# A change to a kernel

A Trainium2 kernel in raw Bass. Each change is traced through the code before it is run; then its result is given, and at the end why.

## The inputs

From the reference program:

~~~python
kernel_name = 'mk_lm_tower_d1_tok_ids1024_r4_f59bf0'
~~~

The reference program's inputs, by name, type and shape:

~~~text
x: int32 [16, 128]
L0_tok_base_weight: float32 [256, 8000]
L0_tok_lora_A: float32 [8000, 16]
L0_tok_lora_B: float32 [16, 256]
L0_attn_Wq: float32 [256, 256]
L0_attn_Wk: float32 [256, 256]
L0_attn_Wv: float32 [256, 512]
L0_attn_Wg: float32 [256, 512]
L0_attn_gk_w1: float32 [256, 16]
L0_attn_gk_w2: float32 [16, 256]
L0_attn_gk_b2: float32 [256]
L0_attn_g_norm_w: float32 [128]
L0_attn_Wo: float32 [512, 256]
L0_ffn_w1: float32 [8, 256, 704]
L0_ffn_w3: float32 [8, 256, 704]
L0_ffn_w2: float32 [8, 704, 256]
~~~

## The kernel

This version passes the check below. Parts that the changes do not touch are left out, as marked.

~~~python
import concourse.bass as bass
from concourse import mybir
from contextlib import ExitStack
B, S, D = 16, 128, 256
VOCAB, RANK = 8000, 16
H, DV, CHUNK = 4, 128, 64
DK = D // H
NV = H * DV
GATE_NORM, EPS = 16.0, 1e-5
E, F = 8, 704
P = 128
KT = D // P
TW = D + RANK
NP = B // 2
PT = 2 * S
FC = -(-F // P)
FT = F - (FC - 1) * P
POS = S // E
ET = B * POS
WCOLS = RANK + 2 * D + 2 * NV
WQK = RANK + 2 * D
C13 = KT * 2 * P
T13 = KT * 2 * FT
W13 = (FC - 1) * C13 + T13
RAW = W13 + FC * D
TABLE_LN_EXP, TABLE_SILU = 6, 18
def need(eng, sem, count):
    if isinstance(count, int) and count <= 0:
        return
    eng.wait_ge(sem, count)
def wait_apart(eng, sem, count, passed):
    need(eng, sem, count)
    eng.sem_inc(passed, 1)
def least(count, top):
    return min(count, top) if isinstance(count, int) else count
def layer_kernel(nc, ids, table, w_attn, w_o, lora_b, w2_bias, g_norm, w13, w2_main, w2_tail,
                 scratch, out):
    f32, f32r, i32 = mybir.dt.float32, mybir.dt.float32r, mybir.dt.int32
    ALU, ACT, AX = mybir.AluOpType, mybir.ActivationFunctionType, mybir.AxisListType
    ctx = ExitStack()
    with ctx:
        def sb(name, shape, dt=f32):
            return ctx.enter_context(nc.sbuf_tensor(name, shape, dt))
        def sem(name):
            return ctx.enter_context(nc.semaphore(name))
# ... lines 46 to 63 left out
        G = sb("G", [P, 2, TW])
        Hres = sb("Hres", [P, B, D])
# ... lines 66 to 69 left out
        stats2 = sb("stats2", [P, 2, 6])
        mv2 = sb("mv2", [P, 2, 2])
# ... lines 72 to 74 left out
        x_hi = sb("x_hi", [P, KT, PT], f32r)
        x_lo = sb("x_lo", [P, KT, PT], f32r)
# ... lines 77 to 79 left out
        sg = sb("sg", [P, 2, NV])
# ... lines 81 to 102 left out
        bank = [ctx.enter_context(nc.psum_tensor(f"bank{n}", [P, 512], f32)) for n in range(8)]
        q_ps, k_ps = bank[0], bank[1]
        xt_ps, xt2_ps = bank[3], bank[2]
# ... lines 106 to 111 left out
        g_ps = [bank[7], bank[6]]
# ... lines 113 to 122 left out
        xt_done, xhi_done, xlo_done = sem("xt_done"), sem("xhi_done"), sem("xlo_done")
# ... lines 124 to 127 left out
        v_done, v_copied, g_done, silu_done = sem("v_done"), sem("v_copied"), sem("g_done"), sem("silu_done")
# ... lines 129 to 131 left out
        wo_done, h2_done, h2_stored = sem("wo_done"), sem("h2_done"), sem("h2_stored")
        bn2_done, mv2_done, veps2_done, rstd2_done, xn2_done = (
            sem("bn2_done"), sem("mv2_done"), sem("veps2_done"), sem("rstd2_done"), sem("xn2_done"))
        xt2_done, x2hi_done, x2lo_done = sem("xt2_done"), sem("x2hi_done"), sem("x2lo_done")
        raw_in = [sem(f"raw_in{s}") for s in range(2)]
# ... lines 137 to 142 left out
        stored = [sem(f"stored{s}") for s in range(2)]
        dve_passed, pool_passed = sem("dve_passed"), sem("pool_passed")
        block = ctx.enter_context(nc.Block())
        def steps(eng, step):
            for i in (-1, 0, 1):
                step(i)
            with eng.Fori(2, NP - 1) as i:
                step(i)
            for i in (NP - 1, NP, NP + 1):
                step(i)
        def on(j):
            return not isinstance(j, int) or 0 <= j < NP
        def experts(eng, expert):
            expert(0, 0)
            expert(1, 1)
            with eng.Fori(1, E // 2) as pair:
                for s in range(2):
                    expert(pair * 2 + s, s)
        def chunk13(c):
            return (c * C13, C13 if c < FC - 1 else T13)
        def chunk2(c):
            return (W13 + c * D, D)
        def rows2(c):
            return P if c < FC - 1 else FT
        def first_chunk(i):
            return not isinstance(i, int) or 0 <= i - 2 < FC
        def first13(c):
            a, n = chunk13(c) if isinstance(c, int) else (c * C13, C13)
            return slice(a, a + n) if isinstance(c, int) else bass.ds(a, n)
        def first2(c):
            rows = slice(0, rows2(c) if isinstance(c, int) else P)
            return rows, slice(W13 + c * D, W13 + (c + 1) * D) if isinstance(c, int) else bass.ds(c * D + W13, D)
        def raw_count(e, s):
            return (e // 2 + 1) * 48 if isinstance(e, int) else (e - s) * 24 + 48
        def x2_view(x2, j):
            return x2[:, :].rearrange("p (e kt i j) -> p kt e i j", e=E, kt=2 * KT, i=POS)[:, :, :, :, bass.ds(j, 1)].rearrange(
                "p kt e i j -> p kt e (i j)")
        def xt2_src():
            return xt2_ps[:, :].rearrange("p (kt e i) -> p kt e i", kt=2 * KT, e=E)
        @block.sync
        def _(sp):
            sp.dma_start(ids_raw[:, :], ids).then_inc(ids_in, 16)
            wa_raw = raw[1][:, 0:KT * WCOLS].rearrange("p (k n) -> p k n", k=KT)
            wa_dram = w_attn.rearrange("(k p) n -> p k n", p=P)
            sp.dma_start(wa_raw[:, :, 0:WQK], wa_dram[:, :, 0:WQK]).then_inc(wa_in, 16)
            sp.dma_start(loraB_sb[:, :], lora_b).then_inc(gates_in, 16)
            sp.dma_start(w2b_sb[:, :], w2_bias).then_inc(gates_in, 16)
            sp.dma_start(gn_sb[:, :], g_norm).then_inc(gn_in, 16)
            for t in range(2):
                sp.wait_ge(gathered[t], 16)
            sp.dma_start(wa_raw[:, :, WQK:WCOLS], wa_dram[:, :, WQK:WCOLS]).then_inc(wa_rest_in, 16)
            sp.dma_start(raw[1][:, KT * WCOLS:KT * WCOLS + H * D].rearrange("p (h n) -> p h n", h=H),
                         w_o.rearrange("(h p) n -> p h n", p=P)).then_inc(wo_in, 16)
            def load_expert(e, s):
                sp.dma_start(raw[s][:, 0:W13], w13[e, :, :]).then_inc(raw_in[s], 16)
                sp.dma_start(raw[s][:, W13:W13 + (FC - 1) * D], w2_main[e, :, :]).then_inc(raw_in[s], 16)
                sp.dma_start(raw[s][0:FT, W13 + (FC - 1) * D:RAW], w2_tail[e, :, :]).then_inc(raw_in[s], 16)
# ... lines 200 to 202 left out
            def store_h2(j):
                sp.wait_ge(h2_done, j + 1)
                sp.dma_start(scratch[:, :, bass.ds(j, 1), :].rearrange("t p j d -> p t (j d)"),
                             Hres[:, bass.ds(j * 2, 2), :]).then_inc(h2_stored, 16)
            with sp.Fori(0, NP) as j:
                store_h2(j)
            sp.wait_ge(h2_stored, 16 * NP)
            def load_residual(e, s):
                sp.dma_start(h_res[:, s, :].rearrange("p (t d) -> p t d", t=2),
                             scratch[:, bass.ds(e * POS, POS), :, :].rearrange("t i j d -> (i j) t d")
                             ).then_inc(res_in[s], 16)
            def store_out(e, s):
                sp.wait_ge(y_done, e + 1)
                sp.dma_start(out[e, :, :] if isinstance(e, int) else
                             out[bass.ds(e, 1), :, :].rearrange("e p n -> p (e n)"),
                             y_out[:, s, :]).then_inc(stored[s], 16)
            sp.wait_ge(x2lo_done, NP)
            load_residual(0, 0)
            load_residual(1, 1)
            def expert(e, s, last=False):
                if not last:
                    sp.wait_ge(w13_lo_done, (e + 1) * FC)
                    sp.wait_ge(w2_lo_done, (e + 1) * FC)
                    if isinstance(e, int):
                        load_expert(e + 2, s)
                    else:
                        sp.dma_start(raw[s][:, 0:W13], w13[bass.ds(e + 2, 1), :, :].rearrange("e p n -> p (e n)")).then_inc(raw_in[s], 16)
                        sp.dma_start(raw[s][:, W13:W13 + (FC - 1) * D], w2_main[bass.ds(e + 2, 1), :, :].rearrange("e p n -> p (e n)")).then_inc(raw_in[s], 16)
                        sp.dma_start(raw[s][0:FT, W13 + (FC - 1) * D:RAW], w2_tail[bass.ds(e + 2, 1), :, :].rearrange("e p n -> p (e n)")).then_inc(raw_in[s], 16)
                store_out(e, s)
                if not last:
                    load_residual(e + 2, s)
# ... lines 235 to 242 left out
        def _(pool):
            def select(n, tile, op, fill, base, step, channel):
                pool.wait_ge(consts, n)
                nc.gpsimd.affine_select(out=tile, in_=tile, compare_op=op, fill=fill, base=base,
                                        pattern=[[step, P]], channel_multiplier=channel).then_inc(consts, 1)
# ... lines 248 to 253 left out
            def gather(j):
                if on(j):
                    for t in range(2):
                        need(pool, gathered[t], 16 * j)
                    nc.gpsimd.tensor_copy(ids_now[:, :], ids_ok[:, bass.ds(j * 2, 2)]).then_inc(ids_sel, 1)
                    need(pool, h_done, j)
                    need(pool, lt_done, j)
                    wait_apart(pool, ids_sel, j + 1, pool_passed)
                    for t in range(2):
                        nc.gpsimd.indirect_dma_start(
                            G[:, t, :], None, table,
                            bass.IndirectOffsetOnAxis(ap=ids_now[:, t:t + 1], axis=0)).then_inc(gathered[t], 16)
            def split_first(c):
                cols = first13(c)
                pool.wait_ge(w13_hi_done, c + 1)
                nc.gpsimd.tensor_tensor(e_lo[:, cols], raw[0][:, cols],
                                        e_hi[:, cols].bitcast(f32), ALU.subtract).then_inc(w13_lo_done, 1)
            def step(i):
                if on(i - 2):
                    j = i - 2
                    need(pool, rstd2_done, j)
                    wait_apart(pool, mv2_done, j + 1, pool_passed)
                    nc.gpsimd.tensor_scalar(veps2[:, :], mv2[:, :, 1], 1.0, EPS, ALU.mult, ALU.add).then_inc(veps2_done, 1)
                    pool.wait_ge(veps2_done, j + 1)
                    need(pool, xn2_done, j)
                    nc.gpsimd.tensor_tensor(rstd2[:, :], veps2[:, :], minus_half[:, 0:2], ALU.pow).then_inc(rstd2_done, 1)
                if on(i + 1):
                    j = i + 1
                    need(pool, rstd_done, j)
                    wait_apart(pool, mv_done, j + 1, pool_passed)
                    nc.gpsimd.tensor_scalar(veps[:, :], mv[:, :, 1], 1.0, EPS, ALU.mult, ALU.add).then_inc(veps_done, 1)
                    pool.wait_ge(veps_done, j + 1)
                    need(pool, xn_done, j)
                    nc.gpsimd.tensor_tensor(rstd[:, :], veps[:, :], minus_half[:, 0:2], ALU.pow).then_inc(rstd_done, 1)
                    if not on(i - 1):
                        gather(j + 1)
                if on(i - 1):
                    j = i - 1
                    for t in range(2):
                        need(pool, rr_done, 2 * j + t - 1)
                        wait_apart(pool, ss_done, 2 * j + t + 1, pool_passed)
                        nc.gpsimd.tensor_scalar(ms[:, t, :], ss[:, t, :], 1.0 / DV, EPS, ALU.mult, ALU.add).then_inc(ms_done, 1)
                        pool.wait_ge(ms_done, 2 * j + t + 1)
                        need(pool, og_done, 2 * j + t - 1)
                        nc.gpsimd.tensor_tensor(rr[:, t, :], ms[:, t, :], minus_half[:, 0:H], ALU.pow).then_inc(rr_done, 1)
                        if t == 0 and on(i + 1):
                            gather(i + 2)
                if first_chunk(i):
                    split_first(i - 2)
            gather(0)
            for i in (-1, 0, 1):
                step(i)
            with pool.Fori(2, NP - 2) as i:
                step(i)
            for i in (NP - 2, NP - 1, NP, NP + 1):
                step(i)
            def expert(e, s):
                for c in range(FC):
                    a, n = chunk13(c)
                    pool.wait_ge(w13_hi_done, (e + 1) * FC + c + 1)
                    nc.gpsimd.tensor_tensor(e_lo[:, a:a + n], raw[1 - s][:, a:a + n],
                                            e_hi[:, a:a + n].bitcast(f32), ALU.subtract).then_inc(w13_lo_done, 1)
            with pool.Fori(0, E // 2 - 1) as pair:
                for s in range(2):
                    expert(pair * 2 + s, s)
            expert(E - 2, 0)
        @block.scalar
        def _(act):
            def copy(dst, src):
                return nc.scalar.activation(dst, src, ACT.Copy)
            def table_set(n):
                act.add_instruction(mybir.InstLoadActFuncSet(
                    name=nc.get_next_instruction_name(), engine=mybir.EngineType.Activation, act_func_set_id=n))
            table_set(TABLE_LN_EXP)
            wa_raw = raw[1][:, 0:KT * WCOLS].rearrange("p (k n) -> p k n", k=KT)
            act.wait_ge(wa_in, 16)
            copy(wa_hi[:, :, 0:WQK], wa_raw[:, :, 0:WQK]).then_inc(wa_hi_done, 1)
            def step(i):
                en, fw, bk, cc = i + 1, i, i - 1, i - 2
                if on(fw):
                    j = fw
                    act.wait_ge(xt_done, j + 1)
                    need(act, v_done, 2 * j)
                    copy(x_hi[:, :, :].rearrange("p k n -> p (k n)"), xt_ps[:, :]).then_inc(xhi_done, 1)
                if isinstance(i, int) and i == 0:
                    act.wait_ge(wa_rest_in, 16)
                    copy(wa_hi[:, :, WQK:], wa_raw[:, :, WQK:]).then_inc(wa_hi_done, 1)
                if on(fw):
                    j = fw
# ... lines 343 to 351 left out
                if first_chunk(i):
                    c = i - 2
                    act.wait_ge(raw_in[0], 48)
                    copy(e_hi[:, first13(c)], raw[0][:, first13(c)]).then_inc(w13_hi_done, 1)
                    rows, cols = first2(c)
                    copy(e_hi[rows, cols], raw[0][rows, cols]).then_inc(w2_hi_done, 1)
                def square(t):
                    j = bk
                    act.wait_ge(pv_done, 2 * j + t + 1)
                    need(act, ss_done, 2 * j + t)
                    nc.scalar.activation(sq[:, :], o_ps[t][:, :], ACT.Square).then_inc(sq_done, 1)
                def o_high(t):
                    j = bk
                    act.wait_ge(ot_done, 2 * j + t + 1)
                    need(act, wo_done, j)
                    copy(o_hi[:, t, :, :].rearrange("p h n -> p (h n)"), o_ps[t][:, :]).then_inc(ohi_done, 1)
                def v_copy(t):
                    j = fw
                    act.wait_ge(v_done, 2 * j + t + 1)
                    need(act, pv_done, 2 * j + t - 1)
                    copy(v_sb[:, t, :], v_ps[:, :]).then_inc(v_copied, 1)
                def silu(t):
                    j = fw
                    act.wait_ge(g_done, 2 * j + t + 1)
                    need(act, og_done, 2 * j + t - 1)
                    nc.scalar.activation(sg[:, t, :], g_ps[t][:, :], ACT.Silu).then_inc(silu_done, 1)
                if on(bk):
                    square(0)
                if on(cc):
                    j = cc
                    act.wait_ge(xt2_done, j + 1)
                    copy(x2_view(x2_hi, j), xt2_src()).then_inc(x2hi_done, 1)
                if on(fw):
                    j = fw
                    act.wait_ge(z_done, j + 1)
                    need(act, gk_done, j)
                    nc.scalar.activation(lsig[:, :], z_ps[:, :], ACT.Abs).then_inc(abs_done, 1)
                    act.wait_ge(abs_done, j + 1)
                    nc.scalar.activation(lsig[:, :], lsig[:, :], ACT.Exp, scale=-1.0).then_inc(exp_done, 1)
                    act.wait_ge(exp_done, j + 1)
                    nc.scalar.activation(lsig[:, :], lsig[:, :], ACT.Ln, bias=1.0).then_inc(ln_done, 1)
                if on(bk):
                    square(1)
                if on(fw):
                    v_copy(0)
                if on(bk):
                    o_high(0)
                if on(fw):
                    j = fw
                    act.wait_ge(cum_done, j + 1)
                    need(act, qg_done, j)
                    nc.scalar.activation(e_pos[:, :, :].rearrange("p k n -> p (k n)"), cum_ps[:, :], ACT.Exp).then_inc(epos_done, 1)
                    need(act, kg_done, j)
                    nc.scalar.activation(e_neg[:, :, :].rearrange("p k n -> p (k n)"), cum_ps[:, :], ACT.Exp, scale=-1.0).then_inc(eneg_done, 1)
                    table_set(TABLE_SILU)
                    silu(0)
                    v_copy(1)
                    silu(1)
                if on(bk):
                    o_high(1)
                if on(fw):
                    table_set(TABLE_LN_EXP)
            for i in (-1, 0, 1):
                step(i)
            with act.Fori(2, NP - 1) as i:
                step(i)
            for i in (NP - 1, NP, NP + 1):
                step(i)
            table_set(TABLE_SILU)
            def w13_high(e, s, c):
                a, n = chunk13(c)
                if c == 0:
                    act.wait_ge(raw_in[1 - s], raw_count(e + 1, 1 - s))
                act.wait_ge(up_done, e * FC + c + 1)
                copy(e_hi[:, a:a + n], raw[1 - s][:, a:a + n]).then_inc(w13_hi_done, 1)
            def w2_high(e, s, c):
                a, n = chunk2(c)
                act.wait_ge(down_done, e * FC + c + 1)
                copy(e_hi[0:rows2(c), a:a + n], raw[1 - s][0:rows2(c), a:a + n]).then_inc(w2_hi_done, 1)
            def expert(e, s, before=True, after=True):
                for c in range(FC):
                    n = e * FC + c
                    r = rows2(c)
                    act.wait_ge(up_done, n + 1)
                    need(act, mul_done, n - 2)
                    w = c % 3 * ET
                    nc.scalar.activation(s_act[0:r, w:w + ET], gu_ps[c % 3][0:r, 0:ET], ACT.Silu).then_inc(act_done, 1)
                    if after:
                        w13_high(e, s, c)
                    if c >= 2 and after:
                        w2_high(e, s, c - 2)
                    if c < 2 and before:
                        w2_high(e - 1, 1 - s, FC - 2 + c)
# ... lines 445 to 452 left out
        def _(dve):
# ... lines 454 to 461 left out
            dve.wait_ge(ids_done, 1)
            nc.vector.tensor_tensor(ids_f[:, :], ids_raw[:, :], ids_f[:, :], ALU.add).then_inc(ids_done, 1)
            dve.wait_ge(ids_done, 2)
            nc.vector.tensor_scalar(ids_ok[:, :], ids_f[:, :], 0.0, float(VOCAB - 1), ALU.max, ALU.min).then_inc(ids_done, 1)
            wa_raw = raw[1][:, 0:KT * WCOLS].rearrange("p (k n) -> p k n", k=KT)
            wo_raw = raw[1][:, KT * WCOLS:KT * WCOLS + H * D]
            wo_hi2 = wo_hi[:, :, :].rearrange("p h n -> p (h n)")
            wo_lo2 = wo_lo[:, :, :].rearrange("p h n -> p (h n)")
            wo_scaled, wo_hi_done = sem("wo_scaled"), sem("wo_hi_done")
            def wa_low(part, cols):
                dve.wait_ge(wa_hi_done, part)
                nc.vector.tensor_tensor(wa_lo[:, :, cols], wa_raw[:, :, cols],
                                        wa_hi[:, :, cols].bitcast(f32), ALU.subtract).then_inc(wa_lo_done, 1)
            wa_low(1, slice(0, WQK))
            def norm(src, j, stats, mv, bn_done, mv_done, rstd_done, xn_done):
                for t in range(2):
                    last = nc.vector.bn_stats(stats[:, t, :], src[:, bass.ds(2 * j + t, 1), :].rearrange("p o d -> p (o d)"))
                last.then_inc(bn_done, 1)
                need(dve, rstd_done, j)
                need(dve, xn_done, j)
                wait_apart(dve, bn_done, j + 1, dve_passed)
                for t in range(2):
                    last = nc.vector.bn_aggr(mv[:, t, :], stats[:, t, :])
                last.then_inc(mv_done, 1)
            def normed(dst, src, j, mv, rstd, xn_done):
                for t in range(2):
                    last = nc.vector.tensor_scalar(
                        dst[:, t, :], src[:, bass.ds(2 * j + t, 1), :].rearrange("p o d -> p (o d)"),
                        mv[:, t, 0:1], rstd[:, t:t + 1], ALU.subtract, ALU.mult)
                last.then_inc(xn_done, 1)
            def step(i):
                en, fw, bk, cc = i + 1, i, i - 1, i - 2
                if on(fw):
                    dve.wait_ge(xhi_done, fw + 1)
                    nc.vector.tensor_tensor(x_lo[:, :, :].rearrange("p k n -> p (k n)"), xt_ps[:, :],
                                            x_hi[:, :, :].rearrange("p k n -> p (k n)").bitcast(f32),
                                            ALU.subtract).then_inc(xlo_done, 1)
                if isinstance(i, int) and i == 0:
                    wa_low(2, slice(WQK, WCOLS))
                if on(cc):
                    j = cc
                    dve.wait_ge(wo_done, j + 1)
                    rows = Hres[:, bass.ds(2 * j, 2), :]
                    nc.vector.tensor_tensor(rows, rows, wo_ps[:, :].rearrange("p (t d) -> p t d", t=2), ALU.add).then_inc(h2_done, 1)
                    need(dve, mv2_done, j)
                    wait_apart(dve, h2_done, j + 1, dve_passed)
                    norm(Hres, j, stats2, mv2, bn2_done, mv2_done, rstd2_done, xn2_done)
                if on(bk):
                    j = bk
                    dve.wait_ge(a_done, j + 1)
                    dve.wait_ge(consts, 9)
                    need(dve, pv_done, 2 * j)
                    for r in range(2):
                        nc.vector.tensor_tensor(
                            am[:, r, :, :, :].rearrange("p a b t -> p (a b) t"),
                            a_ps[r][:, :].rearrange("p (n t) -> p n t", t=P),
                            mask[:, :].unsqueeze(1).broadcast_to([P, 4, P]), ALU.mult).then_inc(am_done, 1)
                if on(cc):
                    j = cc
                    dve.wait_ge(rstd2_done, j + 1)
                    need(dve, xt2_done, j)
                    normed(xn2, Hres, j, mv2, rstd2, xn2_done)
                if on(en):
                    j = en
                    dve.wait_ge(lora_done, j + 1)
                    for t in range(2):
                        dve.wait_ge(gathered[t], 16 * j + 16)
                    nc.vector.tensor_tensor(Hres[:, bass.ds(2 * j, 2), :], G[:, :, 0:D],
                                            lora_ps[:, :].rearrange("p (t d) -> p t d", t=2), ALU.add).then_inc(h_done, 1)
                    need(dve, mv_done, j)
                    wait_apart(dve, h_done, j + 1, dve_passed)
                    norm(Hres, j, stats, mv, bn_done, mv_done, rstd_done, xn_done)
                def sums(t):
                    j = bk
                    dve.wait_ge(sq_done, 2 * j + t + 1)
                    need(dve, ms_done, 2 * j + t - 1)
                    nc.vector.tensor_reduce(ss[:, t, :], sq[:, :].rearrange("p (h n) -> p h n", h=H), AX.X,
                                            ALU.add).then_inc(ss_done, 1)
                def gated(t):
                    j = bk
                    dve.wait_ge(rr_done, 2 * j + t + 1)
                    dve.wait_ge(silu_done, 2 * j + t + 1)
                    need(dve, ot_done, 2 * j + t - 1)
                    for h in range(H):
                        cols = slice(h * DV, (h + 1) * DV)
                        last = nc.vector.scalar_tensor_tensor(og[:, t, cols], o_ps[t][:, cols], rr[:, t, h:h + 1],
                                                              sg[:, t, cols], ALU.mult, ALU.mult)
                    last.then_inc(og_done, 1)
                def o_low(t):
                    j = bk
                    dve.wait_ge(ohi_done, 2 * j + t + 1)
                    nc.vector.tensor_tensor(o_lo[:, t, :, :].rearrange("p h n -> p (h n)"), o_ps[t][:, :],
                                            o_hi[:, t, :, :].rearrange("p h n -> p (h n)").bitcast(f32),
                                            ALU.subtract).then_inc(olo_done, 1)
                if on(cc):
                    j = cc
                    dve.wait_ge(x2hi_done, j + 1)
                    nc.vector.tensor_tensor(x2_view(x2_lo, j), xt2_src(), x2_view(x2_hi, j).bitcast(f32),
                                            ALU.subtract).then_inc(x2lo_done, 1)
                if on(bk):
                    sums(0)
                if on(fw):
# ... lines 564 to 566 left out
                    nc.vector.scalar_tensor_tensor(gk[:, :, :].rearrange("p a b -> p (a b)"), z_ps[:, :], 0.0,
                                                   lsig[:, :], ALU.min, ALU.subtract).then_inc(gk_done, 1)
                if first_chunk(i):
                    c = i - 2
                    rows, cols = first2(c)
                    dve.wait_ge(w2_hi_done, c + 1)
                    nc.vector.tensor_tensor(e_lo[rows, cols], raw[0][rows, cols], e_hi[rows, cols].bitcast(f32),
                                            ALU.subtract).then_inc(w2_lo_done, 1)
                if on(en):
                    j = en
# ... lines 577 to 597 left out
                if isinstance(i, int) and i == 0:
# ... lines 599 to 603 left out
                    dve.wait_ge(wo_hi_done, 1)
                    nc.vector.tensor_tensor(wo_lo2, wo_raw, wo_hi2.bitcast(f32), ALU.subtract).then_inc(wa_lo_done, 1)
            for i in (-1, 0, 1):
                step(i)
# ... lines 608 to 611 left out
            def w2_low(e, s, c):
                a, n = chunk2(c)
                r = rows2(c)
                dve.wait_ge(w2_hi_done, (e + 1) * FC + c + 1)
                nc.vector.tensor_tensor(e_lo[0:r, a:a + n], raw[1 - s][0:r, a:a + n],
                                        e_hi[0:r, a:a + n].bitcast(f32), ALU.subtract).then_inc(w2_lo_done, 1)
            def result(e, s):
                dve.wait_ge(down_done, (e + 1) * FC)
                dve.wait_ge(res_in[s], (e // 2 + 1) * 16 if isinstance(e, int) else (e - s) * 8 + 16)
                need(dve, stored[s], (e // 2) * 16 if isinstance(e, int) else (e - s) * 8)
                for t in range(2):
                    last = nc.vector.tensor_tensor(y_out[:, s, t * D:(t + 1) * D], y_ps[t][:, 0:D],
                                                   h_res[:, s, t * D:(t + 1) * D], ALU.add)
                last.then_inc(y_done, 1)
            def expert(e, s, before=True, after=True):
                for c in range(FC):
                    n = e * FC + c
                    r = rows2(c)
                    w = c % 3 * ET
                    if c == 1 and before:
                        result(e - 1, 1 - s)
                    dve.wait_ge(act_done, n + 1)
                    need(dve, hlo_done, n - 2)
                    up = gu_ps[c % 3][:, ET:2 * ET] if r == P else gu_ps[c % 3][FT:2 * FT, 0:ET]
                    nc.vector.tensor_tensor(h32[0:r, w:w + ET], s_act[0:r, w:w + ET], up, ALU.mult).then_inc(mul_done, 1)
                    dve.wait_ge(mul_done, n + 1)
                    need(dve, down_done, n - 2)
                    nc.vector.tensor_copy(h_hi[0:r, w:w + ET], h32[0:r, w:w + ET]).then_inc(hhi_done, 1)
                    dve.wait_ge(hhi_done, n + 1)
                    nc.vector.tensor_tensor(h_lo[0:r, w:w + ET], h32[0:r, w:w + ET],
                                            h_hi[0:r, w:w + ET].bitcast(f32), ALU.subtract).then_inc(hlo_done, 1)
                    if c >= 2 and after:
                        w2_low(e, s, c - 2)
                    if c < 2 and before:
                        w2_low(e - 1, 1 - s, FC - 2 + c)
# ... lines 647 to 655 left out
        def _(pe):
            mm = nc.tensor.matmul
            def split_mm(out, w_pairs, x_pairs):
                n = len(w_pairs)
                for k, ((wh, wl), (xh, xl)) in enumerate(zip(w_pairs, x_pairs)):
                    mm(out, wh, xh, start=k == 0, stop=False)
                    mm(out, wh, xl, start=False, stop=False)
                    last = mm(out, wl, xh, start=False, stop=k == n - 1)
                return last
            COL_Q, COL_K, COL_G, COL_V = RANK, RANK + D, RANK + 2 * D, RANK + 2 * D + NV
            def weights(c0, n):
                return [(wa_hi[:, k, c0:c0 + n], wa_lo[:, k, c0:c0 + n]) for k in range(KT)]
            def tokens(c0, n):
                return [(x_hi[:, k, c0:c0 + n], x_lo[:, k, c0:c0 + n]) for k in range(KT)]
            pe.wait_ge(consts, 9)
            pe.wait_ge(gates_in, 32)
            def step(i):
                en, fw, bk, cc = i + 1, i, i - 1, i - 2
                if on(fw):
                    j = fw
                    pe.wait_ge(xn_done, j + 1)
                    need(pe, olo_done, 2 * j - 3)
                    for t in range(2):
                        for k in range(KT):
                            last = nc.tensor.transpose(xt_ps[:, k * PT + t * S:k * PT + (t + 1) * S],
                                                       xn[:, t, k * P:(k + 1) * P], ident[:, :])
                    last.then_inc(xt_done, 1)
                def output_projection(t):
                    j = cc
                    if isinstance(j, int) and j == 0:
                        pe.wait_ge(wa_lo_done, 3)
                    need(pe, silu_done, least(2 * j + 3, 2 * NP))
                    pe.wait_ge(olo_done, 2 * j + t + 1)
                    return split_mm(wo_ps[:, t * D:(t + 1) * D],
                                    [(o_hi[:, t, h, :], o_lo[:, t, h, :]) for h in range(H)],
                                    [(wo_hi[:, h, :], wo_lo[:, h, :]) for h in range(H)])
                def lora_transpose():
                    j = en
                    for t in range(2):
                        pe.wait_ge(gathered[t], 16 * j + 16)
                    need(pe, xg_copied, j)
                    for t in range(2):
                        last = nc.tensor.transpose(small_ps[0:RANK, t * S:(t + 1) * S], G[:, t, D:TW], ident[:, :])
                    last.then_inc(lt_done, 1)
                def lora():
                    j = en
                    pe.wait_ge(lt_copied, j + 1)
                    need(pe, h2_done, j - 2)
                    for t in range(2):
                        last = mm(lora_ps[:, t * D:(t + 1) * D], loraT[:, t * S:(t + 1) * S], loraB_sb[:, :],
                                  start=True, stop=True)
                    last.then_inc(lora_done, 1)
                if on(cc):
                    output_projection(0)
                if on(bk):
                    j = bk
                    pe.wait_ge(kg_done, j + 1)
                    pe.wait_ge(v_copied, 2 * j + 2)
                    for t in range(2):
                        for m in range(2):
                            for r in range(2):
                                rows = slice(r * DK, (r + 1) * DK)
                                cols = slice((t * 2 + m) * P, (t * 2 + m + 1) * P)
                                last = mm(a_ps[r][:, cols], kg[rows, m, t * S:(t + 1) * S],
                                          qg[rows, m, t * S:(t + 1) * S], start=True, stop=True)
                    last.then_inc(a_done, 1)
                if on(cc):
                    output_projection(1).then_inc(wo_done, 1)
                if on(fw):
                    j = fw
                    pe.wait_ge(xlo_done, j + 1)
                    if isinstance(j, int) and j == 0:
                        pe.wait_ge(wa_lo_done, 1)
                    need(pe, silu_done, 2 * j)
                    split_mm(small_ps[0:RANK, PT:2 * PT], weights(0, RANK), tokens(0, PT)).then_inc(xg_done, 1)
                if on(fw):
                    j = fw
                    need(pe, qg_done, j)
                    for m in range(KT):
                        last = split_mm(q_ps[:, m * PT:(m + 1) * PT], weights(COL_Q + m * P, P), tokens(0, PT))
                    last.then_inc(q_done, 1)
                if on(en):
                    lora_transpose()
                if on(fw):
                    j = fw
                    need(pe, kg_done, j)
                    for m in range(KT):
                        last = split_mm(k_ps[:, m * PT:(m + 1) * PT], weights(COL_K + m * P, P), tokens(0, PT))
                    last.then_inc(k_done, 1)
                if on(en):
                    lora()
                def values(t):
                    j = bk
                    pe.wait_ge(am_done, 2 * j + 2)
                    if t == 0:
                        need(pe, xlo_done, least(j + 2, NP))
                        need(pe, olo_done, 2 * j - 1)
                    else:
                        need(pe, x2lo_done, j)
                        need(pe, olo_done, 2 * j)
                    for h in range(H):
                        last = mm(o_ps[t][:, h * DV:(h + 1) * DV], am[:, h % 2, t, h // 2, :],
                                  v_sb[:, t, h * DV:(h + 1) * DV], start=True, stop=True)
                    last.then_inc(pv_done, 1)
                def output_gate(t):
                    j = fw
                    if isinstance(j, int) and j == 0:
                        pe.wait_ge(wa_lo_done, 2)
                    if t == 0:
                        need(pe, h_done, least(j + 2, NP))
                        need(pe, h2_done, j - 1)
                    else:
                        pe.wait_ge(xg_copied, j + 1)
                        need(pe, lt_copied, least(j + 2, NP))
                    split_mm(g_ps[t][:, :], tokens(t * S, S), weights(COL_G, NV)).then_inc(g_done, 1)
                def v_proj(t):
                    j = fw
                    if t == 0:
                        need(pe, am_done, 2 * j)
                    else:
                        pe.wait_ge(v_copied, 2 * j + 1)
                    split_mm(v_ps[:, :], tokens(t * S, S), weights(COL_V, NV)).then_inc(v_done, 1)
                def o_transpose(t):
                    j = bk
                    pe.wait_ge(og_done, 2 * j + t + 1)
                    for h in range(H):
                        last = nc.tensor.transpose(o_ps[t][:, h * P:(h + 1) * P], og[:, t, h * DV:(h + 1) * DV], ident[:, :])
                    last.then_inc(ot_done, 1)
                if on(bk):
                    values(0)
                if on(cc):
                    j = cc
                    pe.wait_ge(xn2_done, j + 1)
                    pe.wait_ge(olo_done, 2 * j + 2)
                    for t in range(2):
                        for k in range(KT):
                            last = nc.tensor.transpose(xt2_ps[:, k * PT + t * S:k * PT + (t + 1) * S],
                                                       xn2[:, t, k * P:(k + 1) * P], ident[:, :])
                    last.then_inc(xt2_done, 1)
                if on(fw):
                    j = fw
                    pe.wait_ge(xg_copied, j + 1)
                    need(pe, am_done, 2 * j - 1)
                    for t in range(2):
                        last = mm(z_ps[:, t * D:(t + 1) * D], xgT[:, t * S:(t + 1) * S], w2b_sb[:, :],
                                  start=True, stop=True)
                    last.then_inc(z_done, 1)
                    output_gate(0)
                if on(bk):
                    values(1)
                if on(fw):
                    v_proj(0)
                if on(fw):
                    j = fw
                    pe.wait_ge(gk_done, j + 1)
                    for t in range(2):
                        for m in range(KT):
                            last = mm(cum_ps[:, m * PT + t * S:m * PT + (t + 1) * S], gk[:, t, m * P:(m + 1) * P],
                                      cum_w[:, :], start=True, stop=True)
                    last.then_inc(cum_done, 1)
                if on(bk):
                    o_transpose(0)
                if on(fw):
                    v_proj(1)
                    output_gate(1)
                if on(bk):
                    o_transpose(1)
            steps(pe, step)
            pe.wait_ge(x2lo_done, NP)
            def up(e, c):
                n = e * FC + c
                pe.wait_ge(w13_lo_done, n + 1)
                need(pe, mul_done, n - 2)
                a, _ = chunk13(c)
                xs = [(x2_hi[:, bass.ds(e * KT * ET + k * ET, ET)], x2_lo[:, bass.ds(e * KT * ET + k * ET, ET)])
                      for k in range(KT)]
                parts = 2 if c < FC - 1 else 1
                width = 2 * P // parts if c < FC - 1 else 2 * FT
                width = P
                for g in range(parts):
                    at = [a + k * parts * P + g * P for k in range(KT)]
                    last = split_mm(gu_ps[c % 3][:, g * ET:(g + 1) * ET],
                                    [(e_hi[:, o:o + width], e_lo[:, o:o + width]) for o in at], xs)
                last.then_inc(up_done, 1)
# ... lines 840 to 855 left out
            def expert(e, s, before=True):
                for c in range(FC):
                    up(e, c)
                    if c >= 2:
                        down(e, c - 2)
                    elif before:
                        down(e - 1, FC - 2 + c)
# ... lines 863 to 869 left out
def kernel(x, L0_tok_base_weight, L0_tok_lora_A, L0_tok_lora_B, L0_attn_Wq, L0_attn_Wk, L0_attn_Wv,
# ... lines 871 to 875 left out
    def a(v):
        return np.asarray(v)
    def chunks(w):
        w = a(w).reshape(E, KT, P, F)
        full = w[:, :, :, :(FC - 1) * P].reshape(E, KT, P, FC - 1, P).transpose(0, 2, 3, 1, 4)
        return full, w[:, :, :, (FC - 1) * P:].transpose(0, 2, 1, 3)
# ... lines 882 to 898 left out
    args = [nc.dram_tensor(k, v.shape, mybir.dt.from_np(v.dtype), kind="ExternalInput").ap() for k, v in arrays.items()]
    scratch = nc.dram_tensor("scratch", [2, S, B // 2, D], mybir.dt.float32, kind="Internal").ap()
    out = nc.dram_tensor("out", [E, P, 2 * D], mybir.dt.float32, kind="ExternalOutput").ap()
# ... lines 902 to 906 left out
~~~

## The check

Each version is built for the chip and then run in the instruction-level simulator with its race detector on. The run must end, and the outputs must be finite and agree with the reference within bounds. A version can fail by a data race, a semaphore race, a deadlock, NaN or inf, wrong values, a read of memory that it has not written, or a refusal by the build. The simulator fills memory that was never written with NaN and refuses most reads of bytes that still belong to an earlier tile. The race detector takes semaphore waits and drains, with what follows from them, as order. Queue order serves between TensorE's matmuls and transposes, except in the row-tile case below; on another engine it does not order a compute instruction's write after an earlier compute instruction's read, whatever the distance. It also counts as data races, when nothing orders them, two engines on one PSUM bank and 32-partition quadrant, reads included; two matmuls from different row tiles of one tiling mode into one bank and quadrant; and two Pool instructions in which different Q7 cores both read or both write the same 16 partitions, the cores being counted from each operand's start partition. A wait on an engine's compute instruction covers its earlier compute instructions. Most reads of SBUF or PSUM bytes last written under another tensor's name are refused, padding included.

## Change 1, to the kernel above

~~~diff
--- before.py
+++ after.py
@@ -152,6 +152,10 @@
                 step(i)
         def on(j):
             return not isinstance(j, int) or 0 <= j < NP
+        def late(j):
+            return isinstance(j, int) and j == NP - 1
+        def gate_bank(j, t):
+            return g_ps[1 - t if late(j) else t]
         def experts(eng, expert):
             expert(0, 0)
             expert(1, 1)
@@ -324,7 +328,6 @@
             def table_set(n):
                 act.add_instruction(mybir.InstLoadActFuncSet(
                     name=nc.get_next_instruction_name(), engine=mybir.EngineType.Activation, act_func_set_id=n))
-            table_set(TABLE_LN_EXP)
             wa_raw = raw[1][:, 0:KT * WCOLS].rearrange("p (k n) -> p k n", k=KT)
             act.wait_ge(wa_in, 16)
             copy(wa_hi[:, :, 0:WQK], wa_raw[:, :, 0:WQK]).then_inc(wa_hi_done, 1)
@@ -370,12 +373,15 @@
                     act.wait_ge(v_done, 2 * j + t + 1)
                     need(act, pv_done, 2 * j + t - 1)
                     copy(v_sb[:, t, :], v_ps[:, :]).then_inc(v_copied, 1)
-                def silu(t):
-                    j = fw
+                def silu(j, t):
                     act.wait_ge(g_done, 2 * j + t + 1)
                     need(act, og_done, 2 * j + t - 1)
-                    nc.scalar.activation(sg[:, t, :], g_ps[t][:, :], ACT.Silu).then_inc(silu_done, 1)
-                if on(bk):
+                    nc.scalar.activation(sg[:, t, :], gate_bank(j, t)[:, :], ACT.Silu).then_inc(silu_done, 1)
+                if on(fw):
+                    table_set(TABLE_LN_EXP)
+                if on(bk):
+                    if late(fw - 1):
+                        silu(NP - 1, 0)
                     square(0)
                 if on(cc):
                     j = cc
@@ -391,6 +397,8 @@
                     act.wait_ge(exp_done, j + 1)
                     nc.scalar.activation(lsig[:, :], lsig[:, :], ACT.Ln, bias=1.0).then_inc(ln_done, 1)
                 if on(bk):
+                    if late(fw - 1):
+                        silu(NP - 1, 1)
                     square(1)
                 if on(fw):
                     v_copy(0)
@@ -404,20 +412,19 @@
                     need(act, kg_done, j)
                     nc.scalar.activation(e_neg[:, :, :].rearrange("p k n -> p (k n)"), cum_ps[:, :], ACT.Exp, scale=-1.0).then_inc(eneg_done, 1)
                     table_set(TABLE_SILU)
-                    silu(0)
+                    if not late(fw):
+                        silu(fw, 0)
                     v_copy(1)
-                    silu(1)
+                    if not late(fw):
+                        silu(fw, 1)
                 if on(bk):
                     o_high(1)
-                if on(fw):
-                    table_set(TABLE_LN_EXP)
             for i in (-1, 0, 1):
                 step(i)
             with act.Fori(2, NP - 1) as i:
                 step(i)
             for i in (NP - 1, NP, NP + 1):
                 step(i)
-            table_set(TABLE_SILU)
             def w13_high(e, s, c):
                 a, n = chunk13(c)
                 if c == 0:
@@ -491,22 +498,7 @@
                 last.then_inc(xn_done, 1)
             def step(i):
                 en, fw, bk, cc = i + 1, i, i - 1, i - 2
-                if on(fw):
-                    dve.wait_ge(xhi_done, fw + 1)
-                    nc.vector.tensor_tensor(x_lo[:, :, :].rearrange("p k n -> p (k n)"), xt_ps[:, :],
-                                            x_hi[:, :, :].rearrange("p k n -> p (k n)").bitcast(f32),
-                                            ALU.subtract).then_inc(xlo_done, 1)
-                if isinstance(i, int) and i == 0:
-                    wa_low(2, slice(WQK, WCOLS))
-                if on(cc):
-                    j = cc
-                    dve.wait_ge(wo_done, j + 1)
-                    rows = Hres[:, bass.ds(2 * j, 2), :]
-                    nc.vector.tensor_tensor(rows, rows, wo_ps[:, :].rearrange("p (t d) -> p t d", t=2), ALU.add).then_inc(h2_done, 1)
-                    need(dve, mv2_done, j)
-                    wait_apart(dve, h2_done, j + 1, dve_passed)
-                    norm(Hres, j, stats2, mv2, bn2_done, mv2_done, rstd2_done, xn2_done)
-                if on(bk):
+                def mask_scores():
                     j = bk
                     dve.wait_ge(a_done, j + 1)
                     dve.wait_ge(consts, 9)
@@ -516,6 +508,25 @@
                             am[:, r, :, :, :].rearrange("p a b t -> p (a b) t"),
                             a_ps[r][:, :].rearrange("p (n t) -> p n t", t=P),
                             mask[:, :].unsqueeze(1).broadcast_to([P, 4, P]), ALU.mult).then_inc(am_done, 1)
+                if on(fw):
+                    dve.wait_ge(xhi_done, fw + 1)
+                    nc.vector.tensor_tensor(x_lo[:, :, :].rearrange("p k n -> p (k n)"), xt_ps[:, :],
+                                            x_hi[:, :, :].rearrange("p k n -> p (k n)").bitcast(f32),
+                                            ALU.subtract).then_inc(xlo_done, 1)
+                if isinstance(i, int) and i == 0:
+                    wa_low(2, slice(WQK, WCOLS))
+                if on(bk) and late(bk):
+                    mask_scores()
+                if on(cc):
+                    j = cc
+                    dve.wait_ge(wo_done, j + 1)
+                    rows = Hres[:, bass.ds(2 * j, 2), :]
+                    nc.vector.tensor_tensor(rows, rows, wo_ps[:, :].rearrange("p (t d) -> p t d", t=2), ALU.add).then_inc(h2_done, 1)
+                    need(dve, mv2_done, j)
+                    wait_apart(dve, h2_done, j + 1, dve_passed)
+                    norm(Hres, j, stats2, mv2, bn2_done, mv2_done, rstd2_done, xn2_done)
+                if on(bk) and not late(bk):
+                    mask_scores()
                 if on(cc):
                     j = cc
                     dve.wait_ge(rstd2_done, j + 1)
@@ -680,11 +691,10 @@
                             last = nc.tensor.transpose(xt_ps[:, k * PT + t * S:k * PT + (t + 1) * S],
                                                        xn[:, t, k * P:(k + 1) * P], ident[:, :])
                     last.then_inc(xt_done, 1)
-                def output_projection(t):
-                    j = cc
+                def output_projection(j, t):
                     if isinstance(j, int) and j == 0:
                         pe.wait_ge(wa_lo_done, 3)
-                    need(pe, silu_done, least(2 * j + 3, 2 * NP))
+                    need(pe, silu_done, min(2 * j + 3, 2 * NP - 2 + 2 * late(j)) if isinstance(j, int) else 2 * j + 3)
                     pe.wait_ge(olo_done, 2 * j + t + 1)
                     return split_mm(wo_ps[:, t * D:(t + 1) * D],
                                     [(o_hi[:, t, h, :], o_lo[:, t, h, :]) for h in range(H)],
@@ -705,8 +715,8 @@
                         last = mm(lora_ps[:, t * D:(t + 1) * D], loraT[:, t * S:(t + 1) * S], loraB_sb[:, :],
                                   start=True, stop=True)
                     last.then_inc(lora_done, 1)
-                if on(cc):
-                    output_projection(0)
+                if on(cc) and not late(cc):
+                    output_projection(cc, 0)
                 if on(bk):
                     j = bk
                     pe.wait_ge(kg_done, j + 1)
@@ -720,7 +730,7 @@
                                           qg[rows, m, t * S:(t + 1) * S], start=True, stop=True)
                     last.then_inc(a_done, 1)
                 if on(cc):
-                    output_projection(1).then_inc(wo_done, 1)
+                    output_projection(cc, 1).then_inc(wo_done, 1)
                 if on(fw):
                     j = fw
                     pe.wait_ge(xlo_done, j + 1)
@@ -757,17 +767,16 @@
                         last = mm(o_ps[t][:, h * DV:(h + 1) * DV], am[:, h % 2, t, h // 2, :],
                                   v_sb[:, t, h * DV:(h + 1) * DV], start=True, stop=True)
                     last.then_inc(pv_done, 1)
-                def output_gate(t):
-                    j = fw
+                def output_gate(j, t):
                     if isinstance(j, int) and j == 0:
                         pe.wait_ge(wa_lo_done, 2)
-                    if t == 0:
+                    if gate_bank(j, t) is bank[7]:
                         need(pe, h_done, least(j + 2, NP))
-                        need(pe, h2_done, j - 1)
+                        need(pe, h2_done, i - 1)
                     else:
                         pe.wait_ge(xg_copied, j + 1)
                         need(pe, lt_copied, least(j + 2, NP))
-                    split_mm(g_ps[t][:, :], tokens(t * S, S), weights(COL_G, NV)).then_inc(g_done, 1)
+                    split_mm(gate_bank(j, t)[:, :], tokens(t * S, S), weights(COL_G, NV)).then_inc(g_done, 1)
                 def v_proj(t):
                     j = fw
                     if t == 0:
@@ -781,8 +790,12 @@
                     for h in range(H):
                         last = nc.tensor.transpose(o_ps[t][:, h * P:(h + 1) * P], og[:, t, h * DV:(h + 1) * DV], ident[:, :])
                     last.then_inc(ot_done, 1)
+                if late(fw - 1):
+                    output_gate(NP - 1, 0)
                 if on(bk):
                     values(0)
+                if late(fw - 1):
+                    output_gate(NP - 1, 1)
                 if on(cc):
                     j = cc
                     pe.wait_ge(xn2_done, j + 1)
@@ -800,7 +813,8 @@
                         last = mm(z_ps[:, t * D:(t + 1) * D], xgT[:, t * S:(t + 1) * S], w2b_sb[:, :],
                                   start=True, stop=True)
                     last.then_inc(z_done, 1)
-                    output_gate(0)
+                    if not late(fw):
+                        output_gate(j, 0)
                 if on(bk):
                     values(1)
                 if on(fw):
@@ -815,9 +829,13 @@
                     last.then_inc(cum_done, 1)
                 if on(bk):
                     o_transpose(0)
+                    if late(bk):
+                        need(pe, h2_done, bk)
+                        output_projection(bk, 0)
                 if on(fw):
                     v_proj(1)
-                    output_gate(1)
+                    if not late(fw):
+                        output_gate(fw, 1)
                 if on(bk):
                     o_transpose(1)
             steps(pe, step)
~~~

### Trace

1. Hunks in order.
- `late(j)` is true only for the Python int 7 (NP = 16 // 2 = 8). `gate_bank(j, t)` swaps `g_ps` for that pair: t=0 to bank 6, t=1 to bank 7.
- ACT: the initial `table_set(TABLE_LN_EXP)` goes. A load of it moves to just before the squares of each step that has `fw`; the trailing loads go.
- ACT: `silu(7, 0)` and `silu(7, 1)` move from step 7 to step 8 (`sg`, `silu_done`, `g_done`, `og_done`).
- DVE: `mask_scores` becomes a function; for bk=7 it runs ahead of the `h2_done` part (`am`, `a_ps`).
- PE: `output_projection(j, t)` changes its `silu_done` bound; for j=7, t=0 moves from step 9 to step 8, behind `o_transpose(0)`.
- PE: `output_gate(7, t)` moves to step 8, its waits chosen by bank.

2. Do the new names work inside the loops? In `Fori` the index is an expression, so `late` gives False and `gate_bank` gives `g_ps[t]`; `is bank[7]` compares the same list object. There `need(pe, h2_done, i - 1)` equals the old j-1, since j is `fw` = i. Steps 7, 8 and 9 on PE and ACT are Python ints (`for i in (NP - 1, NP, NP + 1)`). The DVE's loop lines 608 to 611 are left out; its printed part starts with `for i in (-1, 0, 1)`. `silu_done` bounds: expression j keeps 2j+3; j=5 gives min(13, 14)=13; j=6 gives min(15, 14)=14; j=7 gives min(17, 16)=16. All are reachable before their users, to be checked below.

3. PE step 7 (fw=7, bk=6, cc=5) now has no gate, so these waits vanish there: `h_done` 8, `h2_done` 6, `xg_copied` 8, `lt_copied` 8. The first asks for 13 silus, done in step 6; `small_ps` asks for 14, also step 6. `z` still waits `xg_copied` 8. No printed wait in step 7 needs silu 15.

4. Does losing `h2_done` 6 let `output_projection(6, 0)` in step 8 overwrite `wo_ps` while the DVE still reads j=5? Bank assignments for `wo_ps`, `lora_ps` and `small_ps` are in left-out lines; the waits of the two gate arms put the first two with bank 7 and the last with bank 6. The step-8 projection waits `olo_done` 13, the `o_low(0)` of j=6. That DVE instruction comes in DVE step 7, after the `h2` add of cc=5, and a wait on an engine's compute instruction covers its earlier compute ones. The read is therefore finished. The other bank-7 reader, silu(6, 0), is count 13, below the 14 awaited. `pe.wait_ge(olo_done, 2 * j + t + 1)` closes it.

5. `output_gate(7, 0)` in step 8 writes bank 6. Last users: silu(6, 1), count 14, awaited by the projection above; `small_ps` copies, awaited by `xg_copied` 8 and `lt_copied` min(9, 8)=8. Its operands `x_hi` and `x_lo` are those of j=7, and no step writes j=8. `wa_hi`, `wa_lo` are not rewritten in printed code. It reaches `g_done` 15.

6. `output_gate(7, 1)` writes bank 7 after `values(0)`. It waits `h_done` 8 and `h2_done` i-1 = 7, the DVE add of j=6 that reads `wo_ps`. So the DVE read and the PE write on bank 7 are ordered. While gate t=0 writes bank 6 the DVE may read bank 7: separate banks, which the Trainium skill's PSUM page permits at once.

7. `output_projection(7, 0)` in step 8 writes bank 7 again. Readers to pass: silu(7, 1) on ACT, count 16, and `silu_done` 16 is awaited; the add of j=6, with `need(pe, h2_done, bk)` = 7. Operands: `o_lo[:, 0]` through `olo_done` 15, and `o_hi[:, 0]` through the DVE's own wait on `ohi_done` 15. ACT's `o_high(1)` writes the other slice. Step 9 then projects t=1 with `start=True`. Does that destroy columns 0 to 255? The Trainium skill's PSUM page says the flag clears bits, not data, and the first group is complete, so they stay. Nothing writes bank 7 in between: `o_transpose(1)` goes to `o_ps[1]`. `wo_done` 8 then covers both halves by PE order.

8. Deadlock walk of step 8. PE: proj(6,0), `a_done` 8, proj(6,1) with `wo_done` 7, gate0, `values(0)`, gate1, `xt2`, `values(1)`, `o_transpose(0)`, proj(7,0), `o_transpose(1)`. DVE: mask needs `a_done` 8 and `pv_done` 14, both earlier; it gives `am_done` 16. Then h2 needs `wo_done` 7 and gives 7, releasing gate1; Pool turns `mv2_done` 7 into `rstd2_done` 7, then `xn2_done` 7 releases `xt2`. ACT: silu0 (`g_done` 15, `og_done` 13), square0 (`pv_done` 15), `x2hi` (`xt2_done` 7), silu1 (`g_done` 16), square1 (`pv_done` 16). `values(1)` needs `x2lo_done` 7, which needs `x2hi`, ahead of square1 on ACT. No loop up to here.

9. Can proj(7,0) block `o_transpose(1)` in a circle? It needs `olo_done` 15, from o_low(0), from o_high(0), from `ot_done` 15, already issued. The DVE's order of `gated` and `o_low` lies in left-out lines 577 to 597. If `gated(1)` comes before `o_low(0)`, it waits `ot_done` 14, silu 16 and rr 16, of which rr 16 needs square1, and none needs this step's `o_transpose(1)`. An `o_low(1)` placed before `o_low(0)` would hang, which PE's waits on `olo_done`, with the lower count for t=0, make unlikely.

10. ACT neighbours. `sg[:, 0]` rewritten in step 8 waits `og_done` 13, the reading of j=6; `sg[:, 1]` waits 14. `gated` waits `silu_done` 15 and 16. `sq` keeps `ss_done`. Step 7's ACT loses its `g_done` waits, which guarded the next overwrite of `x_hi`; there is none. Each of these counters (`silu_done`, `g_done`, `og_done`, `ss_done`) still has one incrementing engine, so no wait on them can be met by foreign increments.

11. Tables: Exp, Ln and Abs in every fw step follow `table_set(TABLE_LN_EXP)`; Silu in steps 0 to 6 follows `TABLE_SILU`. Step 7 still loads SILU, step 8 has no `fw` and therefore keeps it for silu(7, t) and for the experts. Square in step 8 runs under the SILU set, and the first `copy` of `wa_hi` runs with no load before it. The Trainium skill's ScalarE page calls cheap functions filler present in every set, and says a back-end pass places loads where needed; it does not list square by name for this set. This stays a small open risk, with ACT lines 343 to 351 left out.

12. DVE `mask_scores` at step 8: `am` is guarded by `pv_done` 14, `a_ps` by `a_done`; `mask` by `consts` 9. The following h2 add touches `Hres` and bank 7 only. `norm` keeps its `wait_apart` on `h2_done` and `bn_done`; `normed` still waits `rstd2_done` 7. After the steps the experts reuse banks only behind `x2lo_done` 8, which follows `wo_done` 8 and hence silu 16.

13. Weighing: no certain fault appears. The riskiest new access is `output_projection(7, 0)` into bank 7, closed by its `silu_done` 16 and `h2_done` 7. Remaining doubts are the copies before any table load and the left-out DVE order. The forecast is a pass.

Verdict before the run: it passes the check (chance of passing: 83 in 100).

### Result

The version passed the check.

## Why change 1 passed

A near version deadlocked:

~~~text
DeadlockException: Deadlock detected!
simulate(): machine quiescent with 6 timeline(s) still parked — deadlock:
  Core 0: PE waits for ACT, ACT waits for PE.
  The program has branches, so an instruction said to be still to come may never run.
  Core 0: PE is stuck at I-2454 (EventSemaphore, just before kernel.py:668): silu_done (Sem143) is 14 and must be >= 15. ACT I-747 (Activation, kernel.py:379) would add 1, but comes 1 instruction after I-746, where ACT is stuck; 1 more instruction would add to it.
[cut]
~~~

From that version to this one (the hunks that bear on the fault; 5 others are left out):

~~~diff
--- before.py
+++ after.py
@@ -688,9 +692,8 @@
                                                        xn[:, t, k * P:(k + 1) * P], ident[:, :])
                     last.then_inc(xt_done, 1)
-                def output_projection(t):
-                    j = cc
+                def output_projection(j, t):
                     if isinstance(j, int) and j == 0:
                         pe.wait_ge(wa_lo_done, 3)
-                    need(pe, silu_done, least(2 * j + 3, 2 * NP))
+                    need(pe, silu_done, min(2 * j + 3, 2 * NP - 2 + 2 * late(j)) if isinstance(j, int) else 2 * j + 3)
                     pe.wait_ge(olo_done, 2 * j + t + 1)
                     return split_mm(wo_ps[:, t * D:(t + 1) * D],
~~~

The change moves `output_gate(NP - 1, 0)`, and with it silu 15, into step 8, behind both projections of pair 6 in the PE queue. The bound in `output_projection` is where this could most easily break: in step 8, `output_projection(6, 0)` is PE's first work. With `min(2 * j + 3, 2 * NP - 2 + 2 * late(j))`, j = 6 gives min(15, 14) = 14, met by `silu(6, 1)` in step 6. j = 7 gives min(17, 16) = 16, which can be met because both late gates are already issued.

The near version's `least(2 * j + 3, 2 * NP)` gives min(15, 16) = 15 for j = 6. The message says the same: `silu_done` "is 14 and must be >= 15". ACT I-747 would add the increment but sits behind I-746, likely the wait `act.wait_ge(g_done, 2 * j + t + 1)` for 15, whose matmul follows the stuck PE wait.

The smaller count still protects the bank: 14 covers `silu(6, 0)` and `silu(6, 1)`, the last gate readers before the late gates. The deciding rule, from the code and the message, is that an in-order queue must not wait for a count whose producer needs a later instruction of that queue.

The trace in hindsight. The forecast was right. Step 2 decided it with min(15, 14) = 14 for j = 6, together with step 3 (silu 14 done in step 6) and step 8, which places gate0 behind proj(6,0). Step 8 does not repeat the silu count, and step 13 names pair 7's projection as riskiest, whereas the near version broke at pair 6's. Steps 4 to 7 rest on left-out bank assignments of `wo_ps` and `small_ps`, and step 9 on the left-out order of `gated` and `o_low`. The pass settles these for the simulator. Step 11's doubt about Square and the first copies without an earlier load is not run on a chip and stays open there.

To carry over. When a producer is moved to a later step of an in-order queue, recompute for the first and last trips every wait on its counter that stands ahead of it on that queue, clamped bounds included.
